# A change to a kernel

A Trainium2 kernel in raw Bass. Each change is traced through the code before it is run; then its result is given, and at the end why.

## The inputs

The reference program's inputs, by name, type and shape:

~~~text
L0_attn_hidden_states: float32 [16, 512, 128]
L0_attn_w_attn: float32 [384, 128]
L0_attn_b_attn: float32 [384]
L0_attn_w_proj: float32 [128, 128]
L0_attn_b_proj: float32 [128]
L0_ffn_Wg: float32 [128, 8]
L0_ffn_bg: float32 [8]
L0_ffn_W1: float32 [8, 128, 512]
L0_ffn_b1: float32 [8, 512]
L0_ffn_W2: float32 [8, 512, 128]
L0_ffn_b2: float32 [8, 128]
L1_attn_w_Q: float32 [128, 128]
L1_attn_w_K: float32 [128, 128]
L1_attn_w_V: float32 [128, 128]
L1_ffn_w_gate: float32 [352, 128]
L1_ffn_w_up: float32 [352, 128]
L1_ffn_w_down: float32 [128, 352]
~~~

## The kernel

This version passes the check below. Parts that the changes do not touch are left out, as marked.

~~~python
from contextlib import ExitStack
import concourse.bass as bass
from concourse import mybir
P = 128
F32 = mybir.dt.float32
BF16 = mybir.dt.bfloat16
U32 = mybir.dt.uint32
I32 = mybir.dt.int32
ALU = mybir.AluOpType
ACT = mybir.ActivationFunctionType
X_AXIS = mybir.AxisListType.X
S = 512
TT = S // P
E = 128
H = 16
D = E // H
G = 4
HG = H // G
VW = 32
PARTS = 3
MAXROW = 96
HALF = P // 2
SLAB = PARTS * D
MAX_ROWS = (MAXROW, 32)
STACK_DMAS = 14
# ... lines 26 to 31 left out
QUADS = G * TT
UNITS = QUADS * HG
PSLOTS = 2 * HG
class Mem:
    def __init__(self, nc, ctx):
        self.nc, self.ctx = nc, ctx
    def sb(self, name, shape, dt=F32):
        return self.ctx.enter_context(self.nc.sbuf_tensor(name, shape, dt))
    def sem(self, name):
        return self.ctx.enter_context(self.nc.semaphore(name))
def stack_parts(sp, stacks, scratch, g, stacked, wanted=(0, 1)):
    for which in wanted:
        stack = stacks[which]
        for half in range(2):
            slots = g * HG + 2 * half
            base = which * PARTS * P * S + slots * S
            def copy(row, part, step, blocks):
                sp.dma_start(stack[row:row + blocks * D, slots:slots + 2, :].rearrange("p h t -> p (h t)"),
                             bass.AP(scratch.tensor, base + part * P * S, [[step * P * S, blocks], [H * S, D], [1, 2 * S]])
                             ).then_inc(stacked, 16)
            for i in range(PARTS):
                blocks = PARTS if half == 0 or i < PARTS - 1 else PARTS - 1
                if which == 0:
                    copy(HALF * half + SLAB * i, i, 0, blocks)
                else:
                    copy(HALF * half + SLAB * i, 0, 1, blocks)
            if half:
                copy(0, PARTS - 1, 0, 1)
def stack_part(eng, stack, scratch, g, which, n, stacked):
    half, i = divmod(n, PARTS) if n < 2 * PARTS else (1, PARTS)
    slots = g * HG + 2 * half
    blocks = 1 if i == PARTS else PARTS if half == 0 or i < PARTS - 1 else PARTS - 1
    row = 0 if i == PARTS else HALF * half + SLAB * i
    part = PARTS - 1 if i == PARTS else i if which == 0 else 0
    step = 0 if which == 0 else 1
    eng.dma_start(stack[row:row + blocks * D, slots:slots + 2, :].rearrange("p h t -> p (h t)"),
                  bass.AP(scratch.tensor, (which * PARTS + part) * P * S + slots * S, [[step * P * S, blocks], [H * S, D], [1, 2 * S]])
                  ).then_inc(stacked, 16)
def stack_max(sp, stack, rowmaxT, g, max_rows):
    for half in range(2):
        slots = g * HG + 2 * half
        for i in range(PARTS):
            row, src = MAX_ROWS[half] + i, (2 * i + half) * 2 * TT
            sp.dma_start(stack[row:row + 1, slots:slots + 2, :].rearrange("p h (t q) -> p (h t) q", q=P),
                         rowmaxT[src:src + 2 * TT, :]).then_inc(max_rows, 16)
# ... lines 77 to 85 left out
class Quantiser:
    def __init__(self, nc, tmp, step, rows, nblocks):
        self.nc, self.step, self.rows, self.nblocks = nc, step, rows, nblocks
# ... lines 89 to 95 left out
    def largest(self, src, part=0, parts=1):
# ... lines 97 to 123 left out
    def scales(self, eng, base, scaled):
        eng.wait_ge(self.step, (base + 1))
        eng.tensor_scalar(self.scale, self.amax, -1.0 / 6.0, -1e-12, ALU.mult, ALU.min).then_inc(scaled, 1)
# ... lines 127 to 136 left out
ST = STEP * TT
TILE = 128
# ... lines 139 to 144 stand in the diff
S_PAIRS = 2
T_BANKS_1 = 3
AHEAD = 10
class Uses:
    def __init__(self, NB, middle, end, ring_of, first, last, ahead, only, pairs):
        self.NB, self.ahead, self.only = NB, ahead, only
# ... lines 151 to 173 left out
    def due(self, table, s):
        found = []
        for kind, k, offset, *batches in table:
            b, rest = divmod(s - offset, QUADS)
# ... lines 178 to 183 left out
def expert_tiles(NB):
    most = 2 * NB * S // TILE + NE - 1
    return -(-most // PAIR) * PAIR
def spare_tiles(NB):
    return expert_tiles(NB) - 2 * NB * S // TILE
def layer_zero(nc, m, psum, dram, NB):
    wqk, wv, x = m["wqk0"], m["wv0"], m["x"]
    ident, ident_bf = m["ident"], m["ident_bf"]
    s_banks, t_banks, pv_bank = psum[0:S_BANKS], psum[S_BANKS:S_BANKS + T_BANKS], psum[7]
    scratch = dram["scratch"]
    LN = 7
    F = 12
    region, TC = routed_rows(NB), -(-expert_tiles(NB) // P)
    WIDTH = {b: 2 if b < NB - 2 else 1 for b in range(NB) if b % 2 or b >= NB - 2}
# ... lines 198 to 203 left out
    END = [("v", 0, -3), ("qk", 0, -14), ("qk", 1, -13), ("proj", 0, F + 21), ("gate", 0, F + 31), ("rank", 0, F + 36),
           ("count", 0, F + 39)]
    ACT_WORK = [("normalise2", 0, F + 26), ("normalise2", 1, F + 27), ("ratio", 0, F + 34)]
# ... lines 207 to 210 left out
    POOL_WORK = [("split_max", g, 4 * g + 4) for g in range(G)]
# ... lines 212 to 216 left out
    SP_WORK = [("max_out", g, 4 * g + 7) for g in range(G)] + [("parts", 0, -11), ("parts", 1, -9)]
# ... lines 218 to 220 left out
    ONLY = {kind: set(WIDTH) for kind in ("gate", "rank", "ratio", "best", "which", "chosen", "find", "before", "shares", "scatter")}
# ... lines 222 to 227 left out
    FIRST, LAST = -30, QUADS * (NB - 1) + F + 40
# ... lines 229 to 233 left out
    with ExitStack() as ctx:
        mem = Mem(nc, ctx)
        sb = lambda name, shape, dt=F32: mem.sb("l0_" + name, shape, dt)
        sem = lambda name: mem.sem("l0_" + name)
        q_stack, k_stack, v_aug = m["q_stack"], m["k_stack"], m["v_aug"]
# ... lines 239 to 243 left out
        rowmax = sb("rowmax", [P, 2, HG * TT])
        rowmax_parts = sb("rowmax_parts", [P, PARTS, HG * TT], BF16)
        rowmax_rest = sb("rowmax_rest", [P, HG * TT])
        rowmaxT = sb("rowmaxT", [PARTS * HG * TT, P], BF16)
# ... lines 248 to 257 left out
        in_step, before = sb("in_step", [P, NE]), sb("before", [P, NE], BF16)
        slot_f, slot = sb("slot_f", [P, ST * 2]), [sb(f"slot{i}", [P, ST * 2], I32) for i in range(2)]
        slots_f, experts_f = m["slots_f"], m["experts_f"]
        earlier, ones = sb("earlier", [P, P], BF16), sb("ones", [P, P], BF16)
# ... lines 262 to 269 left out
        s_mm, s_read, t_mm, t_read = sem("s_mm"), sem("s_read"), sem("t_mm"), sem("t_read")
        stats_done, ln_step, xn_ready = sem("stats_done"), sem("ln_step"), sem("xn_ready")
        split_step = [sem("q_split_step"), sem("k_split_step")]
        parts_out = [sem("q_parts_out"), sem("k_parts_out")]
# ... lines 274 to 276 left out
        stacked = [sem(f"stacked{g}") for g in range(G)]
        rowmax_step, max_rows = sem("rowmax_step"), sem("max_rows")
# ... lines 279 to 286 left out
        def group_end(kind, b, g):
            return at[(kind, QUADS * b + TT * g + TT - 1, HG - 1)] + 1
# ... lines 289 to 303 left out
        def zero(eng, stack, cleared, heads=slice(0, H)):
# ... lines 305 to 324 left out
            def first_queries(g):
                sp.wait_ge(parts_out[0], 16)
                sp.wait_ge(q_cleared[0], 1)
                if g == 1:
                    sp.wait_ge(stacked[0], 96)
                stack_half(sp, 0, g, 0)
# ... lines 331 to 553 left out
            def scores_for_max(a, j):
                b, quad = divmod(a, QUADS)
                g, t = divmod(quad, TT)
                h_ = g * HG + j
                if t == 0 and j == 0:
                    pe.wait_ge(stacked[g], 96 * (b + 1))
                if b < 2 and t == 0 and j == 0 and g == 0:
                    pe.wait_ge(q_cleared[b], 1)
                    pe.wait_ge(k_cleared[b], 3)
                bank = s_bank(("max", a, j))
                t = TT - 1 - t
                nc.tensor.matmul(bank[:, 0:keys(t)], q_stack[b % 2][0:MAXROW, h_, t * P:(t + 1) * P],
                                 k_stack[b % 2][0:MAXROW, h_, 0:keys(t)], start=True, stop=True).then_inc(s_mm, 1)
# ... lines 567 to 611 left out
            def turned_max(b, g):
                pe.wait_ge(rowmax_step, 4 * (b * G + g + 1))
                bank = t_bank(("rowmax", b, g))[:, :].bitcast(BF16)
                nc.tensor.transpose(bank[0:PARTS * HG * TT, 0:P], rowmax_parts[:, :, :].rearrange("p a n -> p (a n)"),
                                    ident_bf[:, :]).then_inc(t_mm, 1)
# ... lines 617 to 762 left out
            def first_keys(g):
                act.wait_ge(parts_out[1], 16)
                act.wait_ge(k_cleared[0], 3)
                if g == 1:
                    act.wait_ge(stacked[0], 96)
                stack_half(act, 0, g, 1)
# ... lines 769 to 813 left out
            def take_max(a, j):
                b, quad = divmod(a, QUADS)
                g, t = divmod(quad, TT)
                bank = written(("max", a, j))
                if t == 0 and j == 0 and b * G + g >= 2:
                    dve.wait_ge(rowmax_step, 4 * (b * G + g - 1))
                if a == 0 and j == 0:
                    dve.wait_ge(masks_set, 5)
                t = TT - 1 - t
                c = j * TT + t
                scores = bank[:, 0:keys(t)]
                nc.vector.tensor_tensor_reduce(scores, scores, m["mask_rows_q"][:, S - keys(t):S], 1.0, LOWEST,
                                               ALU.add, ALU.max, rowmax[:, g % 2, c:c + 1]).then_inc(s_read, 1)
# ... lines 827 to 1035 left out
def experts(nc, m, psum, dram, NB):
    ident = m["ident"]
    xT_bank, h_bank, y_bank = psum[0:2], psum[2:6], psum[6:8]
    NJ, BOTH = expert_tiles(NB) // PAIR, PAIR * TILE
    last_row = NE * routed_rows(NB) + (FIRST_TILES + spare_tiles(NB) - 1) * TILE
    CH, FIRST_SLOTS, CHUNKS_OF_SLOTS = NB * TT * 2, 0, 4
    weights4, turns = fp4_weights(dram), fp4_turns(m)
    FIRST_PART, PARTS4 = 3, 3
# ... lines 1044 to 1051 stand in the diff
        sb = lambda name, shape, dt=F32: mem.sb("experts_" + name, shape, dt)
        sem = lambda name: mem.sem("experts_" + name)
        rows = [sb(f"rows{k}", [P, PAIR, E]) for k in range(LANES)]
        w1_of, w1 = m["w1"].rearrange("p (e f) -> p e f", e=NE), [sb(f"w1_{k}", [P, PAIR, FC * P]) for k in range(LANES)]
# ... lines 1056 to 1059 left out
        rowsT = [sb(f"rowsT{k}", [P, BOTH]) for k in range(2)]
        slot_now, chosen_rows = sb("slot_now", [P, TT * 2], I32), sb("chosen_rows", [P, TT * 2, E])
        stats, mean_var, rstd = sb("stats", [P, TT, 6]), sb("mean_var", [P, TT, 2]), sb("rstd", [P, 4, TT])
        x, xn, xnT, wqk, wv, v_aug = m["x"], sb("xn", [P, TT, E]), m["xnT"], m["wqk1"], m["wv1"], m["v_aug"]
# ... lines 1064 to 1069 stand in the diff
        qk_parts = [free[:, S + which * PARTS * S // 2:S + (which + 1) * PARTS * S // 2].bitcast(BF16).rearrange("p (a n) -> p a n", a=PARTS)
                    for which in range(2)]
        fp4_tmp = {"scales": sb("fp4_scales", [P, 4, HID // BLOCK]), "quotient": sb("fp4_quotient", [P, HID]),
# ... lines 1073 to 1078 stand in the diff
        fp4_loaded, fp4_step, fp4_made = sem("fp4_loaded"), sem("fp4_step"), sem("fp4_made")
        fp4_scaled, fp4_sized, fp4_rounded = sem("fp4_scaled"), sem("fp4_sized"), sem("fp4_rounded")
        slot_step, queries_cleared = sem("slot_step"), sem("queries_cleared")
# ... lines 1082 to 1084 left out
        split_step, parts_out, stacked = m["split_step"], m["parts_out"], m["stacked"]
        stack_set, w1_copied = sem("stack_set"), sem("w1_copied")
# ... lines 1087 to 1099 left out
        def parts_of(which):
            return bass.AP(scratch.tensor, which * PARTS * P * S, [[S, P], [P * S, PARTS], [1, S]])
        def stack_early(eng, j, which):
            if j == STACK[which]:
# ... lines 1104 to 1111 stand in the diff
                k = j % LANES
                if j >= LANES:
                    sp.wait_ge(xT_mm, j - LANES + 1)
                for i in range(PAIR):
                    n = PAIR * j + i
                    row = sp.value_load(m["tile_row"][0:1, n:n + 1], min_val=0, max_val=last_row)
                    sp.dma_start(rows[k][:, i, :], dram["rows_in"][bass.DynSlice(row, TILE), :]).then_inc(loaded[k], 16)
            def store(j):
                k = j % LANES
                sp.wait_ge(y_ready, j + 1)
                sp.dma_start(dram["rows_out"][PAIR * j:PAIR * (j + 1)].rearrange("s p e -> p s e"), y[k][:, :, :]).then_inc(stored[k], 16)
            for j in range(3):
                load(j)
            for slot_, rows_, width, src in weights4:
                sp.dma_start(w4[0:rows_, slot_, 0:width], src).then_inc(fp4_loaded, 16)
# ... lines 1127 to 1132 stand in the diff
                    if j == PARTS_OUT[which]:
                        sp.wait_ge(split_step[which], 4)
                        sp.dma_start(parts_of(which), qk_parts[which]).then_inc(parts_out[which], 16)
                stack_early(sp, j, 0)
            for k in range(LANES):
                sp.wait_ge(stored[k], 16 * len(range(k, NJ, LANES)))
        @block.gpsimd
        def _(pool):
            def gather(b, k):
                if k == 0:
                    pool.wait_ge(slot_step, SLOT_STEPS)
                    if b == 0:
                        for lane in range(LANES):
                            pool.wait_ge(stored[lane], 16 * len(range(lane, FIRST_TILES * NE // PAIR, LANES)))
# ... lines 1147 to 1156 left out
            def factors(b):
# ... lines 1158 to 1169 left out
                nc.gpsimd.tensor_tensor(t, t, var, ALU.mult).then_inc(ln_step, 1)
                pool.wait_ge(ln_step, base + 4)
# ... lines 1172 to 1177 stand in the diff
                    pool.wait_ge(h_mm, 2 * (j - LANES + 1))
                for i in range(PAIR):
                    e = expert_of(pool, j, i)
                    nc.gpsimd.tensor_copy(w1[j % LANES][:, i, :], w1_of[:, e, :]).then_inc(w1_copied, 1)
                for b in range(2):
                    if 0 <= j - GATHER[b] < TT:
                        for k in range(2):
                            gather(b, 2 * (j - GATHER[b]) + k)
                    if j == FACTORS[b]:
# ... lines 1187 to 1192 stand in the diff
            def turned_rows(j):
# ... lines 1194 to 1202 stand in the diff
                if j >= 2:
                    pe.wait_ge(h_ready, 2 * (j - 1))
                for c in range(FC):
                    for i in range(PAIR):
                        at0 = c % 2 * BOTH + i * TILE
# ... lines 1208 to 1211 left out
            def expert_rows(j):
                if j >= 2:
                    pe.wait_ge(y_ready, j - 1)
                if turn_of(j) is not None:
                    slot_, c, cols, rows_, _ = turns[turn_of(j)]
                    pe.wait_ge(fp4_made, len(weights4))
                    nc.tensor.transpose(y_bank[j % 2][0:cols, BOTH:BOTH + rows_], w4[0:rows_, slot_, c:c + cols],
                                        ident[0:rows_, 0:rows_])
                if early_turn(j) is not None:
                    kind, b, half = early_turn(j)
                    bank = y_bank[j % 2][:, BOTH:2 * BOTH]
                    if kind == "xnT":
                        pe.wait_ge(xn_ready, b + 1)
                    elif half == 0:
                        pe.wait_ge(y_ready, XNT[0] + 2)
                    if kind in ("q", "k"):
                        nc.tensor.matmul(bank, wqk[:, "qk".index(kind), :], xnT[:, half * S // 2:(half + 1) * S // 2], start=True, stop=True)
# ... lines 1229 to 1234 left out
                for s in range(PAIR):
                    e = expert_of(pe, j, s)
                    for c in range(FC):
                        if s == 0 and c % 2 == 0:
                            pe.wait_ge(h_ready, 2 * j + c // 2 + 1)
                        last = nc.tensor.matmul(y_bank[j % 2][:, s * E:(s + 1) * E], hT[j % 2][:, c, s * P:(s + 1) * P],
                                                m["w2"][:, e, c, :], start=c == 0, stop=c == FC - 1)
                last.then_inc(y_mm, 1)
            for j in range(-2, NJ):
                if j == -1:
# ... lines 1245 to 1252 stand in the diff
        def _(act):
            act.wait_ge(m["experts_loaded"], 64)
            nc.scalar.activation(warm[:, :], m["b1"][:, 0, 0:1], ACT.Gelu)
            for j in range(NJ):
                pair = [expert_of(act, j, i) for i in range(PAIR)]
                if j >= 2:
                    act.wait_ge(y_mm, j - 1)
                for c in range(FC):
                    if c % 2 == 0:
                        act.wait_ge(h_mm, 2 * j + c // 2 + 1)
                    for i, e in enumerate(pair):
                        at0 = c % 2 * BOTH + i * TILE
                        last = nc.scalar.activation(hT[j % 2][:, c, i * TILE:(i + 1) * TILE],
                                                    h_bank[j % 2 * 2 + c // 2][:, at0:at0 + TILE], ACT.Gelu, bias=m["b1"][:, e, c:c + 1])
# ... lines 1267 to 1272 stand in the diff
            def quantise_weights(k, part):
# ... lines 1274 to 1276 left out
                if part == 0:
# ... lines 1278 to 1281 left out
                    quantiser.largest(w).then_inc(fp4_step, 1)
# ... lines 1283 to 1323 left out
            def first_rows(b, t):
                rows = chosen_rows[:, 2 * t:2 * t + 2, :]
# ... lines 1326 to 1355 left out
            def first_split(which, second):
                f, parts, step = qk_f[which], qk_parts[which], split_step[which]
                if second == 0:
                    dve.wait_ge(y_ready, (QUERIES, KEYS)[which] + 2)
                dve.wait_ge(step, 2 * second)
                nc.vector.tensor_copy(parts[:, second, :], f[:, :]).then_inc(step, 1)
                dve.wait_ge(step, 2 * second + 1)
                dst = parts[:, 2, :] if second else f[:, :]
                nc.vector.tensor_tensor(dst, f[:, :], parts[:, second, :], ALU.subtract).then_inc(step, 1)
            def take_early(j):
                kind, b, half = early_turn(j)
                bank = y_bank[j % 2][:, BOTH:2 * BOTH]
                if kind == "xnT":
                    nc.vector.tensor_copy(xnT[:, half * S // 2:(half + 1) * S // 2], bank)
                if kind in ("q", "k"):
# ... lines 1371 to 1380 stand in the diff
                nc.vector.memset(rows_of(0, HALF).bitcast(U32), 0).then_inc(stack_set, 1)
                if i < 2:
                    dve.wait_ge(stack_set, i + 1)
                    nc.vector.memset(rows_of(MAX_ROWS[1], MAX_ROWS[1] + PARTS).bitcast(F32), MINUS_ONES)
            for j in range(-2, NJ):
                if j + 2 < NJ:
# ... lines 1387 to 1393 stand in the diff
                    if turn_of(j) is not None:
                        _, _, cols, rows_, dst = turns[turn_of(j)]
                        nc.vector.tensor_copy(dst, y_bank[j % 2][0:cols, BOTH:BOTH + rows_])
                    if early_turn(j) is not None:
                        take_early(j)
                    if j >= LANES:
                        dve.wait_ge(stored[j % LANES], 16 * (j // LANES))
                    for i, e in enumerate(pair):
                        last = nc.vector.tensor_tensor(y[j % LANES][:, i, :], y_bank[j % 2][:, i * E:(i + 1) * E], m["b2"][:, e, :], ALU.add)
                    last.then_inc(y_ready, 1)
# ... lines 1404 to 1409 left out
                    for b in range(2):
                        if 0 <= j - ROWS[b] < TT:
                            first_rows(b, j - ROWS[b])
                        if j == NORMALISE[b]:
                            first_normalise(b)
# ... lines 1415 to 1422 stand in the diff
    s_pairs, t_banks, pv_bank = m["bank_pairs"], psum[4:4 + T_BANKS_1], psum[7]
    scratch = dram["scratch"]
    NC = len(CHUNKS)
    LN = 7
    F = AHEAD
# ... lines 1428 to 1431 left out
    EARLY, FULL, THIRD = set(range(NB - 2)), set(range(NB - 3)), {NB - 3}
    MIDDLE = [("rowmax", g, 4 * g + 6) for g in range(G)] + [
        ("xnT", 0, -15), ("xqT", 0, F + 32, EARLY), ("xqT", 0, F + 27, LATE)]
# ... lines 1435 to 1441 stand in the diff
            ("down", 0, F + 37, LATE), ("down", 1, F + 37, LATE)]
# ... lines 1443 to 1450 stand in the diff
    ACT_WORK += [("last_xsizes", i, F + 20, LAST_ONE) for i in range(2)] + [("last_hsizes", i, F + 23 + i, LAST_ONE) for i in range(2)]
# ... lines 1452 to 1462 left out
    POOL_WORK = [("split_max", g, 4 * g + 5) for g in range(G)]
# ... lines 1464 to 1470 stand in the diff
                  ("add_down", 0, F + 55, FULL), ("add_down", 0, F + 48, THIRD)]
# ... lines 1472 to 1486 stand in the diff
    with ExitStack() as ctx:
        mem = Mem(nc, ctx)
        sb = lambda name, shape, dt=F32: mem.sb("l1_" + name, shape, dt)
        sem = lambda name: mem.sem("l1_" + name)
        q_stack, k_stack, v_aug = m["q_stack"][::-1], m["k_stack"][::-1], m["v_aug"]
# ... lines 1492 to 1503 stand in the diff
        xn4, xq, xqT = sb("xn4", [P, TT * E]), sb("xq", [P, TT * E]), sb("xqT", [P, S])
# ... lines 1505 to 1507 left out
        s_mm, s_read, t_mm, t_read = sem("s_mm"), sem("s_read"), sem("t_mm"), sem("t_read")
# ... lines 1509 to 1515 stand in the diff
        x_step, x_scaled, x_sized, x_rounded, x_quant = sem("x_step"), sem("x_scaled"), sem("x_sized"), sem("x_rounded"), sem("x_quant")
# ... lines 1517 to 1535 left out
        def group_end(kind, b, g):
            return at[(kind, QUADS * b + TT * g + TT - 1, HG - 1 if kind == "exp" else 1)] + 1
# ... lines 1538 to 1540 left out
        def _(sp):
            def stack(b, g):
                for which in range(2):
                    sp.wait_ge(parts_out[which], 16 * (b + 1))
# ... lines 1545 to 1553 stand in the diff
                    sp.wait_ge(stacked[G - 1], 16 * STACK_DMAS * b)
                sp.dma_start(parts_of(which), qk_parts[which][:, :, :]).then_inc(parts_out[which], 16)
            def max_out(b, g):
                sp.wait_ge(t_read, at[("rowmax", b, g)] + 1)
                stack_max(sp, q_stack[b % 2], rowmaxT, g, max_rows)
# ... lines 1559 to 1562 left out
            def last_store(b, i):
                sp.wait_ge(s_read, at[("last_down", b, i)] + 1)
                sp.dma_start(out[b].rearrange("(t p) e -> p t e", p=P)[:, 2 * i:2 * i + 2, :],
                             half_of(result[:, b % 2, :], i).rearrange("p (t e) -> p t e", t=2)).then_inc(last_stored, 16)
            for s in slots:
                for kind, b, k in due(SP_WORK, s):
                    if kind == "max_out":
# ... lines 1570 to 1577 stand in the diff
                        store(b)
                    if kind == "last_store":
# ... lines 1580 to 1584 left out
        def _(pool):
# ... lines 1586 to 1595 left out
            def combine(b, part):
                pair = chosen_rows[:, :, :].rearrange("p (t k) e -> p t k e", k=2)
# ... lines 1598 to 1634 left out
            def split(b, which):
                f, parts, step = qk_f[which], qk_parts[which], split_step[which]
                base = 4 * b
                pool.wait_ge(t_read, at[("qk", b, which)] + 1)
                if b >= 1:
                    pool.wait_ge(parts_out[which], 16 * b)
                nc.gpsimd.tensor_scalar(parts[:, 0, :], f[:, :], 1.0, 0.0, ALU.mult, ALU.add).then_inc(step, 1)
                pool.wait_ge(step, base + 1)
                nc.gpsimd.tensor_tensor(f[:, :], f[:, :], parts[:, 0, :], ALU.subtract).then_inc(step, 1)
                pool.wait_ge(step, base + 2)
                nc.gpsimd.tensor_scalar(parts[:, 1, :], f[:, :], 1.0, 0.0, ALU.mult, ALU.add).then_inc(step, 1)
                pool.wait_ge(step, base + 3)
                nc.gpsimd.tensor_tensor(parts[:, 2, :], f[:, :], parts[:, 1, :], ALU.subtract).then_inc(step, 1)
# ... lines 1648 to 1658 stand in the diff
                pool.wait_ge(rowmax_step, 4 * n + 2)
                nc.gpsimd.tensor_copy(parts[:, 1, :], rest[:, :]).then_inc(rowmax_step, 1)
                pool.wait_ge(rowmax_step, 4 * n + 3)
                nc.gpsimd.tensor_tensor(parts[:, 2, :], rest[:, :], parts[:, 1, :], ALU.subtract).then_inc(rowmax_step, 1)
            def add_x(b):
                pool.wait_ge(s_read, at[("out", b, G - 1)] + 1)
# ... lines 1665 to 1735 left out
        def _(pe):
# ... lines 1737 to 1746 left out
            def scores_for_max(a, pair):
                b, quad = divmod(a, QUADS)
                g, t = divmod(quad, TT)
                if t == 0 and pair == 0:
                    pe.wait_ge(stacked[g], 16 * STACK_DMAS * (b + 1))
                banks = s_pair(("max", a, pair))
                t = TT - 1 - t
                for half in range(2):
                    rows, h_ = slice(HALF * half, HALF * (half + 1)), g * HG + pair + 2 * half
                    last = nc.tensor.matmul(banks[:, half * S:(half + 1) * S], q_stack[b % 2][rows, h_, t * P:(t + 1) * P],
                                            k_stack[b % 2][rows, h_, :], start=True, stop=True)
                last.then_inc(s_mm, 1)
            def scores_for_exp(a, j):
                b, quad = divmod(a, QUADS)
                g, t = divmod(quad, TT)
                h_ = g * HG + j
# ... lines 1763 to 1796 left out
            def turned_max(b, g):
                pe.wait_ge(rowmax_step, 4 * (b * G + g + 1))
                bank = t_bank(("rowmax", b, g))[:, :].bitcast(BF16)
                nc.tensor.transpose(bank[0:PARTS * HG * TT, 0:P], rowmax_parts[:, :, :].rearrange("p a n -> p (a n)"),
                                    ident_bf[:, :]).then_inc(t_mm, 1)
# ... lines 1802 to 1872 left out
            def last_down(b, i):
                pe.wait_ge(t_read, at[("last_turn", b, (i, NC - 1))] + 1)
                pair = s_pair(("last_down", b, i))
# ... lines 1876 to 1925 left out
        def _(act):
# ... lines 1927 to 1934 left out
            def read(kind, b, k):
# ... lines 1936 to 1967 left out
                if kind == "down":
                    if b >= 2:
                        act.wait_ge(stored[b % 2], 16 * (b // 2))
                    nc.scalar.copy(result[:, b % 2, k * S // 2:(k + 1) * S // 2], bank[:, 0:S // 2]).then_inc(t_read, 1)
                if kind == "last_xqT":
                    act.wait_ge(s_mm, at[("up", b - 1, 1)] + 1)
                    nc.scalar.copy(xqT[:, 2 * k * P:(2 * k + 2) * P], bank[:, 0:2 * P]).then_inc(t_read, 1)
# ... lines 1975 to 1977 left out
                if kind == "last_turn":
# ... lines 1979 to 1981 left out
                    nc.scalar.copy(hqT[0:r, chunk, 2 * i * P:(2 * i + 2) * P], bank[0:r, 0:2 * P]).then_inc(t_read, 1)
            def take_out(b, g):
                act.wait_ge(pv_done, QUADS * b + (g + 1) * TT)
                n = b * G + g
# ... lines 1986 to 1994 stand in the diff
                    act.wait_ge(x_rounded, b)
# ... lines 1996 to 2006 left out
            for s in slots:
                for j in range(HG):
# ... lines 2009 to 2012 left out
                    if j == 1 and uses.exp_quad(s - 2) is not None and uses.exp_quad(s - 2) % TT == TT - 1:
                        take_out(*divmod(uses.exp_quad(s - 2) // TT, G))
                    if uses.exp_quad(s) is not None:
                        exp(uses.exp_quad(s), j)
                for kind, b, k in due(END, s):
# ... lines 2018 to 2025 stand in the diff
                        xw.sizes(act, QUANT_STEPS * b, x_sized)
# ... lines 2027 to 2037 left out
        def _(dve):
# ... lines 2039 to 2041 left out
            def take_max(a, pair):
                b, quad = divmod(a, QUADS)
                g, t = divmod(quad, TT)
                banks = written(("max", a, pair))
                if t == 0 and pair == 0 and b * G + g >= 2:
                    dve.wait_ge(rowmax_step, 4 * (b * G + g - 1))
                largest = rowmax[:, g % 2, :].rearrange("p (k i t) -> p i k t", k=2, t=TT)[:, pair, :, TT - 1 - t]
                nc.vector.tensor_reduce(largest, banks[:, :].rearrange("p (k n) -> p k n", k=2), X_AXIS, ALU.max).then_inc(s_read, 1)
# ... lines 2050 to 2112 left out
            def last_x(b, i):
                w, src = last_xw[i], half_of(xn4, i)
# ... lines 2115 to 2129 left out
            def last_h(b, i):
                w, src = last_hw[i], half_of(h, i)
# ... lines 2132 to 2199 left out
def build(nc, ins, out, NB):
    with ExitStack() as ctx:
        mem = Mem(nc, ctx)
        dram = dict(ins)
        dram["rows_in"] = nc.dram_tensor("rows_in", [NE * routed_rows(NB) + (FIRST_TILES + spare_tiles(NB)) * TILE, E], F32, kind="Internal").ap()
        dram["rows_out"] = nc.dram_tensor("rows_out", [expert_tiles(NB), TILE, E], F32, kind="Internal").ap()
        dram["b1_by_expert"] = dram["b1"].rearrange("p (e c) -> p e c", e=NE)
        dram["scratch"] = nc.dram_tensor("scratch", [2, PARTS, P, S], BF16, kind="Internal").ap()
        m = {
            "x": mem.sb("x_res", [P, NB, S]),
            "ident": mem.sb("ident", [P, P]), "ident_bf": mem.sb("ident_bf", [P, P], BF16),
# ... lines 2211 to 2219 left out
        m["q_stack"] = [mem.sb(f"q_stack{i}", [P, H, S], BF16) for i in range(2)]
        m["k_stack"] = [mem.sb(f"k_stack{i}", [P, H, S], BF16) for i in range(2)]
        m["v_aug"] = [mem.sb(f"v_aug{i}", [P, TT, H, VW]) for i in range(2)]
        m["slots"] = mem.sb("slots", [P, NB * TT * 2], I32)
        m["shares"] = mem.sb("shares", [P, NB * TT * 2])
# ... lines 2225 to 2230 stand in the diff
        m["stacked"] = [mem.sem(f"l1_stacked{g}") for g in range(G)]
        m["x_loaded"] = [mem.sem(f"x_loaded{i}") for i in range(4)]
        m["experts_loaded"] = mem.sem("experts_loaded")
        m["bank_pairs"] = [ctx.enter_context(nc.psum_tensor(f"pair{i}", [P, 2 * S], F32)) for i in range(2)]
        psum = [pair[:, k * S:(k + 1) * S] for pair in m["bank_pairs"] for k in range(2)]
        psum += [ctx.enter_context(nc.psum_tensor(f"bank{i}", [P, S], F32)) for i in range(4, 8)]
        with ExitStack() as until_experts:
            mem = Mem(nc, until_experts)
# ... lines 2239 to 2278 left out
~~~

## The check

Each version is built for the chip and then run in the instruction-level simulator with its race detector on. The run must end, and the outputs must be finite and agree with the reference within bounds. A version can fail by a data race, a semaphore race, a deadlock, NaN or inf, wrong values, a read of memory that it has not written, or a refusal by the build. The simulator fills memory that was never written with NaN and refuses most reads of bytes that still belong to an earlier tile.

## Change 1, to the kernel above

~~~diff
--- before.py
+++ after.py
@@ -139,6 +139,7 @@
 PAIR = 2
 FIRST_TILES = 8
 RUNS = 2 * NE
+EARLY_QUADS = 8
 LANES = 4
 S_BANKS = 3
 T_BANKS = 4
@@ -1044,8 +1045,9 @@
     SLOT_STEPS, LN = 7 + 5 * CHUNKS_OF_SLOTS, 7
     FIRST_TURN = FIRST_PART + PARTS4 * len(weights4) + 4
     FIRST_STACK = FIRST_PART + PARTS4 * len(weights4)
-    GATHER, ROWS, FACTORS, NORMALISE = (38, 46), (36, 51), (45, 60), (42, 57)
-    XNT, KEYS, QUERIES, VALUES = (43, 58), 45, 47, 49
+    GATHER, ROWS, FACTORS, NORMALISE = (38, 46), (36, 51), (45, 59), (42, 56)
+    XNT, KEYS, QUERIES, VALUES = (43, 57), 45, 47, 49
+    MAXIMA = expert_tiles(NB) // PAIR - EARLY_QUADS
     SPLIT, PARTS_OUT, STACK = (49, 47), (52, 50), (53, 52)
     with ExitStack() as ctx:
         mem = Mem(nc, ctx)
@@ -1064,6 +1066,7 @@
         q_stack, k_stack, scratch = m["q_stack"][1], m["k_stack"][1], dram["scratch"]
         hT = [sb(f"hT{k}", [P, FC, BOTH]) for k in range(2)]
         y = [sb(f"y{k}", [P, PAIR, E]) for k in range(LANES)]
+        rowmax, rowmax_parts, rowmax_rest, rowmaxT = m["rowmax"], m["rowmax_parts"], m["rowmax_rest"], m["rowmaxT"]
         w4 = sb("fp4_w", [P, len(weights4), HID])
         free = w4[:, :, :].rearrange("p k n -> p (k n)")
         qk_f = [free[:, 0:S], sb("k_f", [P, S])]
@@ -1073,6 +1076,8 @@
                    "rounder": sb("fp4_rounder", [P, HID])}
         loaded = [sem(f"loaded{k}") for k in range(LANES)]
         stored = [sem(f"stored{k}") for k in range(LANES)]
+        max_made, max_taken, max_turned, max_copied = sem("max_made"), sem("max_taken"), sem("max_turned"), sem("max_copied")
+        rowmax_step, max_rows = m["rowmax_step"], m["max_rows"]
         xT_mm, xT_ready = sem("xT_mm"), sem("xT_ready")
         h_mm, h_ready = sem("h_mm"), sem("h_ready")
         y_mm, y_ready = sem("y_mm"), sem("y_ready")
@@ -1104,8 +1109,14 @@
                 eng.wait_ge(parts_out[which], 16)
                 eng.wait_ge(stack_set, 3)
             if 0 <= j - STACK[which] < STACK_DMAS:
-                g, n = divmod(j - STACK[which], STACK_DMAS // 2)
-                stack_part(eng, (q_stack, k_stack)[which], scratch, g, which, n, stacked[g])
+                for i in range(2):
+                    g, n = divmod(2 * (j - STACK[which]) + i, STACK_DMAS // 2)
+                    stack_part(eng, (q_stack, k_stack)[which], scratch, g, which, n, stacked[g])
+        def rows_bank(j):
+            return xT_bank[j % 2][:, 0:BOTH] if j <= MAXIMA else y_bank[j % 2][:, BOTH:2 * BOTH]
+        def max_of(j, pair):
+            g, t = divmod(j - MAXIMA, TT)
+            return g, TT - 1 - t, 2 * (j - MAXIMA) + pair
         @block.sync
         def _(sp):
             def load(j):
@@ -1127,6 +1138,9 @@
             for j in range(NJ + 1):
                 if j + 3 < NJ:
                     load(j + 3)
+                if j == NJ - 1:
+                    sp.wait_ge(max_copied, 1)
+                    stack_max(sp, q_stack, rowmaxT, 0, max_rows)
                 if j >= 1:
                     store(j - 1)
                 for which in range(2):
@@ -1172,6 +1186,20 @@
                 nc.gpsimd.tensor_scalar(t, t, -0.5, 1.5, ALU.mult, ALU.add).then_inc(ln_step, 1)
                 pool.wait_ge(ln_step, base + 5)
                 nc.gpsimd.tensor_tensor(r, r, t, ALU.mult).then_inc(ln_step, 1)
+            def clear_queries(half):
+                rows = m["q_stack"][0][HALF * (1 - half):HALF * (2 - half), :, :].rearrange("p (g j) t -> p g (j t)", j=HG)
+                pool.wait_ge(w1_copied, PAIR * NJ)
+                nc.gpsimd.memset(rows[:, :, 2 * half * S:2 * (half + 1) * S].bitcast(U32), 0).then_inc(queries_cleared, 1)
+            def split_first_max():
+                src, parts, rest = rowmax[:, 0, :], rowmax_parts, rowmax_rest
+                pool.wait_ge(max_taken, 2 * TT)
+                nc.gpsimd.tensor_copy(parts[:, 0, :], src).then_inc(rowmax_step, 1)
+                pool.wait_ge(rowmax_step, 1)
+                nc.gpsimd.tensor_tensor(rest[:, :], src, parts[:, 0, :], ALU.subtract).then_inc(rowmax_step, 1)
+                pool.wait_ge(rowmax_step, 2)
+                nc.gpsimd.tensor_copy(parts[:, 1, :], rest[:, :]).then_inc(rowmax_step, 1)
+                pool.wait_ge(rowmax_step, 3)
+                nc.gpsimd.tensor_tensor(parts[:, 2, :], rest[:, :], parts[:, 1, :], ALU.subtract).then_inc(rowmax_step, 1)
             pool.wait_ge(m["experts_loaded"], 64)
             for j in range(NJ):
                 if j >= LANES:
@@ -1187,6 +1215,9 @@
                         factors(b)
             for i in range(TT):
                 pool.wait_ge(gathered[i], 64)
+            for half in range(2):
+                clear_queries(half)
+            split_first_max()
         @block.tensor
         def _(pe):
             pe.wait_ge(m["experts_loaded"], 64)
@@ -1194,9 +1225,30 @@
                 pe.wait_ge(loaded[j % LANES], 16 * PAIR * (j // LANES + 1))
                 if j >= 2:
                     pe.wait_ge(xT_ready, j - 1)
+                if j > MAXIMA:
+                    pe.wait_ge(y_ready, j - 3)
                 for s in range(PAIR):
-                    last = nc.tensor.transpose(xT_bank[j % 2][:, s * P:(s + 1) * P], rows[j % LANES][:, s, :], ident[:, :])
+                    last = nc.tensor.transpose(rows_bank(j)[:, s * P:(s + 1) * P], rows[j % LANES][:, s, :], ident[:, :])
                 last.then_inc(xT_mm, 1)
+            def scores_for_max(j, pair):
+                g, t, n = max_of(j, pair)
+                if n == 0:
+                    pe.wait_ge(xT_ready, MAXIMA + 1)
+                else:
+                    pe.wait_ge(max_taken, n)
+                if n % (2 * TT) == 0:
+                    pe.wait_ge(stacked[g], 16 * STACK_DMAS)
+                for half in range(2):
+                    part, h_ = slice(HALF * half, HALF * (half + 1)), g * HG + pair + 2 * half
+                    last = nc.tensor.matmul(m["bank_pairs"][0][:, half * S:(half + 1) * S], q_stack[part, h_, t * P:(t + 1) * P],
+                                            k_stack[part, h_, :], start=True, stop=True)
+                last.then_inc(max_made, 1)
+            def turned_max():
+                pe.wait_ge(rowmax_step, 4)
+                pe.wait_ge(xT_ready, NJ - 1)
+                bank = y_bank[NJ % 2][:, BOTH:2 * BOTH].bitcast(BF16)
+                nc.tensor.transpose(bank[0:PARTS * HG * TT, 0:P], rowmax_parts[:, :, :].rearrange("p a n -> p (a n)"),
+                                    m["ident_bf"][:, :]).then_inc(max_turned, 1)
             def hidden(j):
                 pe.wait_ge(xT_ready, j + 1)
                 pe.wait_ge(w1_copied, PAIR * (j + 1))
@@ -1245,8 +1297,14 @@
                     hidden(0)
                 if j + 2 < NJ:
                     turned_rows(j + 2)
+                if j >= MAXIMA:
+                    scores_for_max(j, 0)
                 if 0 < j + 1 < NJ:
                     hidden(j + 1)
+                if j >= MAXIMA:
+                    scores_for_max(j, 1)
+                if j == NJ - 2:
+                    turned_max()
                 if j >= 0:
                     expert_rows(j)
         @block.scalar
@@ -1267,6 +1325,9 @@
                     if c % 2:
                         last.then_inc(h_ready, 1)
                 stack_early(act, j, 1)
+                if j == NJ - 2:
+                    act.wait_ge(max_turned, 1)
+                    nc.scalar.copy(rowmaxT[:, :], y_bank[NJ % 2][:, BOTH:2 * BOTH].bitcast(BF16)[0:PARTS * HG * TT, 0:P]).then_inc(max_copied, 1)
         @block.vector
         def _(dve):
             dve.wait_ge(m["experts_loaded"], 64)
@@ -1371,10 +1432,12 @@
                     nc.vector.tensor_copy(qk_f["qk".index(kind)][:, half * S // 2:(half + 1) * S // 2], bank)
                 if kind == "v":
                     nc.vector.tensor_copy(v_aug[0][:, 2 * half:2 * half + 2, :, 0:D], bank.rearrange("p (t h d) -> p t h d", t=2, h=H))
-            def clear_queries(half):
-                rows = m["q_stack"][0][HALF * (1 - half):HALF * (2 - half), :, :].rearrange("p (g j) t -> p g (j t)", j=HG)
-                dve.wait_ge(w1_copied, PAIR * NJ)
-                nc.vector.memset(rows[:, :, 2 * half * S:2 * (half + 1) * S].bitcast(U32), 0).then_inc(queries_cleared, 1)
+            def take_max(j, pair):
+                g, t, n = max_of(j, pair)
+                dve.wait_ge(max_made, n + 1)
+                largest = rowmax[:, g % 2, :].rearrange("p (k i t) -> p i k t", k=2, t=TT)[:, pair, :, t]
+                nc.vector.tensor_reduce(largest, m["bank_pairs"][0][:, :].rearrange("p (k n) -> p k n", k=2), X_AXIS, ALU.max
+                                        ).then_inc(max_taken, 1)
             def upper_constants(i):
                 stack = (*m["k_stack"], m["q_stack"][1])[i]
                 rows_of = lambda first, end: stack[first:end, :, :].rearrange("p (g j) t -> p g (j t)", j=HG)[:, :, 2 * S:4 * S]
@@ -1387,7 +1450,10 @@
                     dve.wait_ge(xT_mm, j + 3)
                     if j >= 0:
                         dve.wait_ge(h_mm, 2 * (j + 1))
-                    nc.vector.tensor_copy(rowsT[j % 2][:, :], xT_bank[j % 2][:, 0:BOTH]).then_inc(xT_ready, 1)
+                    nc.vector.tensor_copy(rowsT[j % 2][:, :], rows_bank(j + 2)).then_inc(xT_ready, 1)
+                if j >= MAXIMA:
+                    for pair in range(2):
+                        take_max(j, pair)
                 if j >= 0:
                     pair = [expert_of(dve, j, i) for i in range(PAIR)]
                     dve.wait_ge(y_mm, j + 1)
@@ -1415,8 +1481,6 @@
                     for which in range(2):
                         if 0 <= j - SPLIT[which] < 2:
                             first_split(which, j - SPLIT[which])
-                    if 0 <= j - (NJ - 3) < 2:
-                        clear_queries(j - (NJ - 3))
 def layer_one(nc, m, psum, dram, NB, out):
     wqk, wv, x = m["wqk1"], m["wv1"], m["x"]
     ident, ident_bf = m["ident"], m["ident_bf"]
@@ -1435,7 +1499,7 @@
     MIDDLE += [("turn", k, at_, batches) for at_, batches in ((F + 44, EARLY), (F + 36, LATE)) for k in range(NC)]
     MIDDLE += [("last_xqT", i, F + 22 + i, LAST_ONE) for i in range(2)]
     MIDDLE += [("last_turn", (i, k), F + 25 + 2 * i, LAST_ONE) for i in range(2) for k in range(NC)]
-    END = [("out", g, F + 4 * g + 6) for g in range(G)] + [("v", 0, 0), ("qk", 0, -9), ("qk", 1, -8)] + [
+    END = [("out", g, F + 4 * g + 6) for g in range(G)] + [("v", 0, 0), ("qk", 0, -9, set(range(2, NB))), ("qk", 0, -8, {1}), ("qk", 1, -8)] + [
         (kind, k, at_, batches) for at_, batches in ((F + 33, EARLY), (F + 28, LATE))
         for kind, k in (("gate", 0), ("gate", 1), ("up", 0), ("gate", 2), ("gate", 3), ("up", 1))]
     END += [("down", 0, F + 45, EARLY), ("down", 1, F + 53, FULL), ("down", 1, F + 46, THIRD),
@@ -1443,8 +1507,7 @@
     END += [(kind, k, F + 22 + i, LAST_ONE) for i in range(2)
             for kind, k in (("last_gate", 2 * i), ("last_gate", 2 * i + 1), ("last_up", i))]
     END += [("last_down", i, F + 26 + i, LAST_ONE) for i in range(2)]
-    ACT_WORK = [("first_keys", g, 3 * (g - 2)) for g in range(2, G)]
-    ACT_WORK += [
+    ACT_WORK = [
         ("normalise4", 0, F + 24, EARLY), ("xsizes", 0, F + 27, EARLY), ("hsizes", 0, F + 36, EARLY),
         ("normalise4", 0, F + 24, LATE), ("xsizes", 0, F + 25, LATE), ("hsizes", 0, F + 29, LATE),
         ("last_warm", 0, F + 17, LAST_ONE), ("last_normalise", 0, F + 20, LAST_ONE)]
@@ -1464,7 +1527,7 @@
     POOL_WORK += [("gather", k, -30 + (0, 1, 3, 4)[k // 2]) for k in range(2 * TT)]
     POOL_WORK += [("combine", 0, -22), ("combine", 1, -21), ("factors", 0, -19), ("normalise", 0, -17),
                   ("split", 0, -8), ("split", 1, -7)]
-    POOL_WORK += [("third_gather", k, -27 + (0, 1, 3, 4)[k // 2]) for k in range(2 * TT)]
+    POOL_WORK += [("third_gather", k, -24 + k // TT) for k in range(2 * TT)]
     POOL_WORK += [("add_x", 0, F + 21, EARLY), ("add_x", 0, F + 21, LATE),
                   ("factors4", 0, F + 23, EARLY), ("factors4", 0, F + 23, LATE), ("factors4", 0, F + 20, LAST_ONE)]
     POOL_WORK += [("xscales", 0, F + 26, EARLY), ("xq", 0, F + 30, EARLY), ("hscales", 0, F + 34, EARLY), ("hq", 0, F + 39, EARLY),
@@ -1472,15 +1535,13 @@
     POOL_WORK += [("xscales", 0, F + 25, LATE), ("xq", 0, F + 26, LATE), ("hscales", 0, F + 29, LATE), ("hq", 0, F + 31, LATE),
                   ("last_hq", 0, F + 25, LAST_ONE)]
     SP_WORK = [("max_out", g, 4 * g + 7) for g in range(G)] + [("parts", 0, -6), ("parts", 1, -5)]
-    SP_WORK += [("first_queries", g, 3 * (g - 2)) for g in range(2, G)]
     SP_WORK += [("stack", g, (-4, -2, 1, 5)[g]) for g in range(G)] + [("store", 0, F + 56, FULL), ("store", 0, F + 49, THIRD), ("store", 0, F + 40, LATE)]
     SP_WORK += [("last_store", i, F + 28 + i, LAST_ONE) for i in range(2)]
-    ONLY = {kind: {0} for kind in ("first_keys", "first_queries")}
-    ONLY["third_gather"] = {2}
+    ONLY = {"third_gather": {2}}
     ONLY["gather"] = set(range(3, NB))
     ONLY.update({kind: set(range(2, NB)) for kind in ("combine", "stats", "factors", "normalise", "xnT")})
     ONLY.update({kind: set(range(1, NB)) for kind in ("qk", "v", "split", "parts", "stack")})
-    FIRST, LAST = 0, QUADS * (NB - 1) + F + 41
+    FIRST, LAST = EARLY_QUADS, QUADS * (NB - 1) + F + 41
     uses = Uses(NB, MIDDLE, END, RING, FIRST, LAST, F, ONLY, True)
     at, due = uses.at, uses.due
     slots = range(FIRST, LAST)
@@ -1492,12 +1553,9 @@
         probs = sb("probs", [P, PSLOTS, S])
         stats, mean_var, rstd = sb("stats", [P, TT, 6]), sb("mean_var", [P, TT, 2]), sb("rstd", [P, 4, TT])
         xn, xnT = sb("xn", [P, TT, E]), m["xnT"]
+        rowmax, rowmax_parts, rowmax_rest, rowmaxT = m["rowmax"], m["rowmax_parts"], m["rowmax_rest"], m["rowmaxT"]
         qk_f = [sb("q_f", [P, S]), sb("k_f", [P, S])]
         qk_parts = [sb("q_parts", [P, PARTS, S], BF16), sb("k_parts", [P, PARTS, S], BF16)]
-        rowmax = sb("rowmax", [P, 2, HG * TT])
-        rowmax_parts = sb("rowmax_parts", [P, PARTS, HG * TT], BF16)
-        rowmax_rest = sb("rowmax_rest", [P, HG * TT])
-        rowmaxT = sb("rowmaxT", [PARTS * HG * TT, P], BF16)
         oT, recip, attn = sb("oT", [P, S]), sb("recip", [P, TT * HG]), sb("attn", [P, 2, TT, E])
         slot_now, chosen_rows = sb("slot_now", [P, TT * 2], I32), sb("chosen_rows", [P, TT * 2, E])
         stats4, mean_var4, rstd4 = sb("stats4", [P, TT, 6]), sb("mean_var4", [P, TT, 2]), sb("rstd4", [P, 4, TT])
@@ -1509,7 +1567,7 @@
         stats_done, ln_step, xn_ready, slot_copied, combined = (
             m[n] for n in ("stats_done", "ln_step", "xn_ready", "slot_copied", "combined"))
         split_step, parts_out, stacked = m["split_step"], m["parts_out"], m["stacked"]
-        rowmax_step, max_rows = sem("rowmax_step"), sem("max_rows")
+        rowmax_step, max_rows = m["rowmax_step"], m["max_rows"]
         pv_done, oT_ready, recip_done, x_done = sem("pv_done"), sem("oT_ready"), sem("recip_done"), sem("x_done")
         gathered = sem("gathered")
         stats4_done, ln4_step, xn4_ready = sem("stats4_done"), sem("ln4_step"), sem("xn4_ready")
@@ -1545,9 +1603,6 @@
                 if b >= 2:
                     sp.wait_ge(t_mm, group_end("exp", b - 2, g))
                 stack_parts(sp, (q_stack[b % 2], k_stack[b % 2]), scratch, g, stacked[g])
-            def first_queries(g):
-                sp.wait_ge(parts_out[0], 16)
-                stack_parts(sp, (q_stack[0], k_stack[0]), scratch, g, stacked[g], (0,))
             def parts(b, which):
                 sp.wait_ge(split_step[which], 4 * (b + 1))
                 if which == 0 and b >= 1:
@@ -1570,8 +1625,6 @@
                         max_out(b, k)
                     if kind == "parts":
                         parts(b, k)
-                    if kind == "first_queries":
-                        first_queries(k)
                     if kind == "stack":
                         stack(b, k)
                     if kind == "store":
@@ -1648,11 +1701,12 @@
             def split_max(b, g):
                 n = b * G + g
                 src, parts, rest = rowmax[:, g % 2, :], rowmax_parts, rowmax_rest
-                pool.wait_ge(s_read, group_end("max", b, g))
-                if n >= 1:
+                if n * TT >= EARLY_QUADS:
+                    pool.wait_ge(s_read, group_end("max", b, g))
+                if n >= 2:
                     before = divmod(n - 1, G)
                     pool.wait_ge(t_mm, at[("rowmax", *before)] + 1)
-                    pool.wait_ge(rowmax_step, 4 * n)
+                pool.wait_ge(rowmax_step, 4 * n)
                 nc.gpsimd.tensor_copy(parts[:, 0, :], src).then_inc(rowmax_step, 1)
                 pool.wait_ge(rowmax_step, 4 * n + 1)
                 nc.gpsimd.tensor_tensor(rest[:, :], src, parts[:, 0, :], ALU.subtract).then_inc(rowmax_step, 1)
@@ -1986,9 +2040,6 @@
                 if n >= 1:
                     act.wait_ge(s_mm, at[("out", *divmod(n - 1, G))] + 1)
                 nc.scalar.copy(oT[:, :], pv_bank[:, :]).then_inc(oT_ready, 1)
-            def first_keys(g):
-                act.wait_ge(parts_out[1], 16)
-                stack_parts(act, (q_stack[0], k_stack[0]), scratch, g, stacked[g], (1,))
             def normalise4(b):
                 act.wait_ge(ln4_step, LN * (b + 1))
                 if b >= 1:
@@ -2018,8 +2069,6 @@
                     if RING[kind] == "t":
                         read(kind, b, k)
                 for kind, b, k in due(ACT_WORK, s):
-                    if kind == "first_keys":
-                        first_keys(k)
                     if kind == "normalise4":
                         normalise4(b)
                     if kind == "xsizes":
@@ -2225,6 +2274,10 @@
         m["tile_row"], m["tile_expert"] = (mem.sb(n, [P, -(-expert_tiles(NB) // P) * P], I32) for n in ("tile_row", "tile_expert"))
         m["fill_at"] = mem.sb("fill_at", [P, NE], I32)
         m["xnT"] = mem.sb("xnT", [P, S])
+        m["rowmax"], m["rowmax_rest"] = mem.sb("rowmax", [P, 2, HG * TT]), mem.sb("rowmax_rest", [P, HG * TT])
+        m["rowmax_parts"] = mem.sb("rowmax_parts", [P, PARTS, HG * TT], BF16)
+        m["rowmaxT"] = mem.sb("rowmaxT", [PARTS * HG * TT, P], BF16)
+        m["rowmax_step"], m["max_rows"] = mem.sem("l1_rowmax_step"), mem.sem("l1_max_rows")
         for name in ("stats_done", "ln_step", "xn_ready", "slot_copied", "combined"):
             m[name] = mem.sem("l1_" + name)
         m["split_step"], m["parts_out"] = ([mem.sem(f"l1_{n}_{name}") for n in "qk"] for name in ("split_step", "parts_out"))
~~~

### Trace

1. Hunks in order.
 - Constants: `EARLY_QUADS = 8`; b=1 `FACTORS` and `NORMALISE` and the second `XNT` each one earlier; `MAXIMA = NJ - 8`.
 - Experts take `rowmax*` from `m`, four new semaphores, and shared `rowmax_step` and `max_rows`.
 - `stack_early` issues two DMAs per trip. `rows_bank` moves turned rows after `MAXIMA` to `y_bank[j % 2][:, 256:512]`.
 - SP adds `stack_max`. Pool adds `clear_queries` and `split_first_max`. PE adds `scores_for_max` into `bank_pairs[0]` and `turned_max` into `y_bank[NJ % 2]`.
 - ACT copies `rowmaxT`. DVE adds `take_max` and loses `clear_queries`.
 - Layer one: `FIRST = 8`, first-stack work removed, `qk` for b=1 at -8, third gather moved, waits changed in `split_max`.
 - `build` allocates the maxima buffers and semaphores.

2. Stacks. `NJ` is not printed as a number; the early work at 53 + 13 = 66 needs at least 67. NJ = 68 serves as an example, with MAXIMA = 60. `2 * (j - STACK) + i` runs 0..27, so `divmod(.., 7)` gives g 0..3 and n 0..6. Each `stacked[g]` gets 7 query and 7 key DMAs: 14 * 16 = 224, equal to `16 * STACK_DMAS`. Group 0 queries are issued at j 53..56 and group 1 at 56..59; they are used from 60 and 64. The counts close, and this replaces the removed `first_keys` and `first_queries`.

3. Do the matmuls read unwritten stack rows? Half 0 uses rows 0:64 of slots 0 and 1; its slabs cover 0..71. Half 1 uses 64:128 of slots 2 and 3; its slabs cover 64..127. Both DMA queues wait `stack_set` 3. `stack_max` writes rows 96..98 of half 0 slots and 32..34 of half 1 slots, outside the rows that the maxima matmuls read. Closed.

4. PSUM pair 0. Rows up to 60 use `xT_bank`. The first scores wait `xT_ready` 61, which the copy of row 60 posts. Later scores wait `max_taken, n`, and DVE waits `max_made, n + 1`. One pair is therefore written and read alternately, n = 0..15. Row 61 already goes to `y_bank[1]`. Closed for these two banks.

5. Deadlock? At trip 60, PE turns row 62 after `y_ready` 59; DVE copies it after `xT_mm` 63; scores n=0; `take_max` n=0; `hidden(61)` needs `xT_ready` 62; scores n=1 need `max_taken` 1. All are reachable. At trip 66 `turned_max` waits `rowmax_step` 4. Pool reaches the split after its own loop, whose last trip needs `h_mm` 128, posted by `hidden(63)`, and after `max_taken` 8, from trip 63. ACT then waits `max_turned` 1, and SP waits `max_copied` 1 at trip 67. No cycle in the printed lines. Pool's factors at 59 need `h_mm` 112, from `hidden(55)`, available when DVE normalises at 56.

6. `y_bank` in turned rows. `turned_rows(61)` at trip 59 waits `y_ready` 58, so DVE has finished tile 57 in `y_bank[1]`, early turn included. `XNT` at 57 and 58 frees the upper half before rows 61 and 62. The write side closes.

7. Read side: does PE write that bank while DVE copies it? At trip 59 DVE copies `rows_bank(61)`, i.e. `y_bank[1]` columns 256:512, after `xT_mm` 62 and `h_mm` 120. PE continues with `hidden(60)`, which waits `xT_ready` 61 (the copy of row 60), then `expert_rows(59)`, writing `y_bank[59 % 2]` columns 0:256. Its printed waits are `y_ready` 58 and `h_ready` 119 and 120. None needs `xT_ready` 62. From trip 60, `scores_for_max(j, 1)` waits for `take_max(j, 0)`, which follows the copy on DVE; at 59 no such score is issued. So the DVE read and the PE write share a bank, unordered, though the bytes differ. Lines 1229-1234 are left out and show no such wait here.

8. The turned maxima. `bank = y_bank[NJ % 2]` at trip NJ - 2 = 66 has the same parity as the tile: both are `y_bank[0]`. Before the transpose, scores n=13 needed `max_taken` 13, so DVE is in trip 66 and its reads of tile 64 are over. The transpose itself is ordered.
 After it PE goes straight to `expert_rows(66)`: `y_ready` 65 is met, then `h_ready` 133 and 134, then matmuls into `y_bank[0][:, 0:256]`. ACT posts `h_ready` 134 after its last Gelu for tile 66, does `stack_early`, waits `max_turned` 1, and only then reads `y_bank[0][0:48, 256:512]`. PE never waits `max_copied`; only SP does. ACT's read and PE's writes are released at almost the same moment.

9. Is sharing a bank with disjoint columns a fault? The Trainium skill's PSUM page says that two different engines on one bank and one 32-partition quadrant at once raise a collision, also at disjoint columns, and that accesses should be guarded by bank and quadrant. ACT reads partitions 0:48, in quadrants 0 and 1; the matmuls write all 128. DVE's addition for tile 66 waits only `y_mm` 67, so it too is unordered with ACT's read. The surrounding protocol guards whole banks: `expert_rows` waits `y_ready` for the bank's former tile.

10. Layer one. First slot 8: `qk` b=1 at 16 - 8 = 8, `split_max` g=1 at 9, `rowmax` g=1 at 10, `max_out` g=1 at 11; the g=0 entries at 5, 6 and 7 drop out and the experts did them. `split_max` n=1 skips the missing `s_read` and `t_mm` entries and needs `rowmax_step` 4, which was posted. `take_max` for g=2 waits 4, the split of g=0. Third gathers fall at 8 and 9, combine at 10. The copy into `rowmaxT` for n=1 is in left-out lines, so its wait on `max_rows` cannot be checked.

11. Operands: the Pool splits and memsets touch SBUF only. The bf16 transpose of [128, 48] gives 48 rows, matching `rowmaxT`, and ACT may read bf16 from PSUM. `clear_queries` on Pool keeps the `w1_copied` wait. SBUF growth is small.

12. Weighing: counts, stacks, slots and progress close. The strongest fault is step 8, an ACT read of `y_bank[(NJ - 2) % 2]` beside PE matmuls into the same bank. Step 7 has the same fault between DVE and PE and is met earlier in program order, though with slacker timing. Both leave values intact if only bytes are compared, so the forecast depends on bank conflicts counting, as the check says they do. A bank race is expected.

Verdict before the run: it fails with a data race (chance of passing: 30 in 100).

### Result

The version failed with a data race.

~~~text
PsumBankConflict: PSUM bank conflict (core 0): PE WRITE(bank7) and the earlier DVE READ(bank7) both use PSUM bank 7, partitions 0-31, and nothing orders them: the earlier instruction is DVE instruction #3138 and engine PE is only synchronized with DVE instructions through #3134.
Prior Instruction I-36978 : DVE TensorCopy wait:S[experts_h_mm]>=120 out=[dt.float32@experts_rowsT1_set:[[256, 128], [1, 256]]] in=[dt.float32@bank7_set+256:[[512, 128], [1, 256]]]  update:S[experts_xT_ready]++1
Current Instruction I-28353 :  PE Matmult out=[dt.float32@bank7_set:[[512, 128], [1, 128]]] in=[dt.float32@w2_set:R[PE_tmp_28351][[4096, 128], [1, 128]], dt.float32@experts_hT1_set:[[1024, 128], [1, 128]]] start_tensor_calc=True stop_tensor_calc=False tile_size=(128, 128) tile_position=(0, 0) 
~~~

## Trying a fix

Step 7 found this: bank 7 is `y_bank[1]`, offset 256 the copy of turned row 61 on DVE, and the unordered matmul belongs to `expert_rows(59)`. A wait for `xT_ready` 62 orders them. Step 8's ACT read needs the same cure, with `max_copied`.

~~~diff
--- before.py
+++ after.py
@@ -1306,4 +1306,7 @@
                 if j == NJ - 2:
                     turned_max()
+                    pe.wait_ge(max_copied, 1)
+                if j + 2 > MAXIMA:
+                    pe.wait_ge(xT_ready, min(j + 3, NJ))
                 if j >= 0:
                     expert_rows(j)
~~~

The copy of row `j + 2` posts `xT_ready` `j + 3` and needs only `turned_rows(j + 2)` and `hidden(j)`, both issued earlier on PE, so the first wait ends. ACT's copy needs `hidden(66)`, `y_mm` 65 and the transpose, all before the second wait. DVE's addition is then ordered through `y_mm`. The remaining risk is a fault hidden so far in layer one, whose wait before writing `rowmaxT` is left out, or in SBUF ordering around `stack_max`. Chance of passing: 75 in 100.

The patched version failed with a data race.

~~~text
RaceCondition: Serialization hazard (Pool instruction with Q7 core 0 writing SBUF partitions 64-79 then Pool instruction with Q7 core 4 writing SBUF partitions 64-79): the earlier instruction is Pool instruction #996 and engine Pool is only synchronized with Pool instructions through #995 when the current instruction issues; two Q7 cores both reading, or both writing, the same 16 SBUF partitions at the same time can corrupt data and hang the Pool engine (seen on trn2 hardware). Make the Pool engine wait for the earlier instruction's completion before it issues the current one.
Earlier instruction:
I-22824 :  PL Memset wait:S[experts_w1_copied]>=136 out=[dt.uint32@q_stack0_set+262144:[[4096, 64], [1024, 4], [1, 512]]] mode=Const constant=0  update:S[experts_queries_cleared]++1
Current instruction:
[cut]
~~~

### A second try, on top of the first

The run reports no bank conflict now; the first fault is gone and one that it hid shows. Pool instruction #996 is `clear_queries(0)`: its output starts at partition 64, so core 0 writes 64-79. The current instruction's text is cut, but its core 4 on 64-79 fits an operand that starts at partition 0 and spans more than 64 partitions. `clear_queries(1)` covers only 0-63, with cores 0-3, so it is the first `tensor_copy` of `split_first_max`. That waits `max_taken` 8, which says nothing of the memsets. The change set this off by moving the clears to Pool. The split needs both completions: `queries_cleared` 2, each memset posting one. The clears already follow the full-width copies through `w1_copied` 136, and the two clears share no partitions.

~~~diff
--- before.py
+++ after.py
@@ -1193,4 +1193,5 @@
             def split_first_max():
                 src, parts, rest = rowmax[:, 0, :], rowmax_parts, rowmax_rest
+                pool.wait_ge(queries_cleared, 2)
                 pool.wait_ge(max_taken, 2 * TT)
                 nc.gpsimd.tensor_copy(parts[:, 0, :], src).then_inc(rowmax_step, 1)
~~~

Both memsets stand before the wait on Pool and post `queries_cleared` without needing anything later, so it ends and brings no cycle. Every later step of the split starts at partition 0 and waits for the one before. The count of 2 assumes that no left-out line posts this semaphore, which its name makes likely. Left-out waits in layer one, above all around `rowmaxT`, remain the main risk. Chance of passing: 77 in 100.

The patched version passed the check.

The run confirms that nothing else fails; the patched version was not run on a chip. It cures both faults: the lines now wait for the reads and the clears. "The split needs both completions" is false: `clear_queries(1)` shares no 16 partitions across cores with the split. "needs only" is false too: DVE's copy follows its addition of tile j - 1. ACT's copy no longer overlaps `expert_rows(66)`. No run tested the `max_copied` wait alone.

## Why change 1 failed

The deciding rule is bank by quadrant, disjoint columns included. It comes from the message and the Trainium skill's PSUM page. By that page a TensorE write beside a VectorE read raises a collision on a chip and can return wrong data if the two overlap in time; not run. Before the change the copy read `xT_bank` and the matmuls wrote `y_bank`, so the banks differed.

The second rule comes from the second run: two Pool instructions whose operands start at different partitions can put two Q7 cores on the same 16 partitions, whatever bytes they touch, and Pool's program order does not keep those cores apart. Before the change DVE cleared the queries, so no Pool memset stood there.

The trace in hindsight. The forecast was right. Step 7 decided it and names the reported pair exactly; step 9 supplied the rule. Step 11 looked at which memory the Pool work touches and at the `w1_copied` wait, and passed over the start partitions, the second fault.

Step 12 ranks step 8 first, but the reported pair is step 7's, which comes earlier in program order; no run compared the two. Step 12 is false in "as the check says they do": the check names data races and does not mention bank conflicts. Step 2 is false in "needs at least 67": SP runs `range(NJ + 1)` and ACT's last stack trip is 52 + 13 = 65, so 66 suffices. Step 9 is false in "waits only `y_mm` 67": that addition also waits for `stored[2]` 256.

The second message's 136 is `PAIR * NJ`, so NJ = 68 and MAXIMA = 60 hold. Step 8 is false in "reads `y_bank[0][0:48, 256:512]`": 128 bf16 columns are fp32 columns 256:320, though the bank and quadrants are the same. No run reported that ACT read; the patched version orders it with `max_copied` before `expert_rows(66)`. Step 10 left `rowmaxT` open on left-out lines.

To carry over. When a buffer moves into the spare columns of a PSUM bank that another engine writes, check every read of those columns against every write to the bank in the same quadrants, above all in the first trip, before neighbouring new waits begin to order the two. When work is moved or added to Pool, also compare the start partitions of operands with no wait between them.
